# A change to a kernel

A Trainium2 kernel in raw Bass. Each change is traced through the code before it is run; then its result is given, and at the end why.

## The inputs

The reference program's inputs, by name, type and shape:

~~~text
x: float32 [16, 128, 256]
ctx_2048: float32 [16, 128, 512]
g_xattn: float32 [1]
g_ffn: float32 [1]
L0_xattn_Wq: float32 [256, 1024]
L0_xattn_Wkv: float32 [512, 2048]
L0_xattn_null_kv: float32 [2, 64]
L0_xattn_Wout: float32 [1024, 256]
L0_xattn_ln_scale: float32 [256]
L0_xattn_ln_bias: float32 [256]
L0_ffn_w_gate: float32 [768, 256]
L0_ffn_w_up: float32 [768, 256]
L0_ffn_w_down: float32 [256, 768]
~~~

## The kernel

This version passes the check below. Parts that the changes do not touch are left out, as marked.

~~~python
from contextlib import ExitStack
import concourse.bass as bass
from concourse import mybir
ALU = mybir.AluOpType
ACT = mybir.ActivationFunctionType
AX = mybir.AxisListType
F32 = mybir.dt.float32
F32R = mybir.dt.float32r
I16 = mybir.dt.int16
U16 = mybir.dt.uint16
I32 = mybir.dt.int32
P = 128
EPS_LN = 1e-5
EPS_OUT = 1e-6
QMAX = 32767.0
# ... lines 16 to 23 stand in the diff
        engine.wait_ge(sem, value)
class Chain:
    def __init__(self, engine, sem, per):
        self.engine, self.sem, self.per = engine, sem, per
    def start(self, call, done=0):
        self.base, self.k = call * self.per, done
    def count(self, ins):
        self.k += 1
        ins.then_inc(self.sem, 1)
    def wait(self):
        self.engine.wait_ge(self.sem, self.base + self.k)
    def link(self, ins):
        self.count(ins)
        self.wait()
    def end(self):
        assert self.k == self.per, (self.k, self.per)
def gated_cross_attention_ffn(nc, x, ctx, g_xattn, g_ffn, Wq, Wkv, null_kv, Wout, ln_scale, ln_bias,
                              w_gate, w_up, w_down, out):
    B, S, D = x.shape
# ... lines 43 to 46 left out
    I = w_gate.shape[0]
    GB = 2
    NG = B // GB
# ... lines 50 to 52 left out
    KI = I // P
    NT = B * S // P
# ... lines 55 to 58 left out
    PRO = (["X", "q0", "q2", "q4", "q6", "k0", "k2", "k4", "k6"] +
           ["V00", "V10", "V01", "X", "V11"])
    PRO_BEFORE = {2: 1, 4: 1, 5: 1, 6: 2, 7: 1, 8: 1, 9: 1}
    PLAN = ([["Q0"], ["Q1"], ["Q2"], ["Q3"], ["Q4"], ["Q5", "V00"], ["Q6", "V10"], ["Q7", "X"]],
            ["V01", "V11", "C", "W"])
    PLAN_PENULT = ([["Q0"], ["Q1"], ["Q2"], ["Q3"], ["Q4"], ["V00"], ["Q5"], ["Q6"]], ["V10", "W"])
    PLAN_FINAL = ([["V01"], ["V11"], ["Q7", "F0"], ["F1"], ["F2"], ["F3"], ["F4"], ["F5", "F6"]],
                  ["F7", "F8", "W"])
    BODY, PENULT, FINAL = ([u for step in steps + [tail] for u in step if u != "C"]
                           for steps, tail in (PLAN, PLAN_PENULT, PLAN_FINAL))
    LOOPED = NG - 2
    def units(g):
        if isinstance(g, str):
            return PRO, 0
        if isinstance(g, int) and g == NG - 1:
            return FINAL, len(PRO) + LOOPED * len(BODY) + len(PENULT)
        return (PENULT if isinstance(g, int) and g == LOOPED else BODY), g * len(BODY) + len(PRO)
    def plan(g):
        if isinstance(g, int) and g >= LOOPED:
# ... lines 78 to 85 left out
    def before(g, of_pro, of_body, of_penult):
        if isinstance(g, str):
            return 0
        if isinstance(g, int) and g > LOOPED:
            return of_pro + LOOPED * of_body + of_penult
        return g * of_body + of_pro
    def copied(g, pos):
        done = sum(map(by_scalar, units(g)[0][:pos + 1]))
        return before(g, *(sum(map(by_scalar, of)) for of in (PRO, BODY, PENULT))) + done
    def low_made(g, pos):
        return before(g, *(sum(map(by_vector_unit, of)) for of in (PRO, BODY, PENULT))) + sum(
            map(by_vector_unit, units(g)[0][:pos + 1]))
    def parity(g, pos):
        if isinstance(g, str) or isinstance(g, int):
            return (units(g)[1] + pos) % 2
        return (len(PRO) + pos) % 2
    def feeds(g):
        return not isinstance(g, int) or g < LOOPED
    x_t = x.rearrange("b s d -> s b d")
    out_t = out.rearrange("b s d -> s b d")
    x2_dram = nc.dram_tensor("x2_scratch", (B, S, D), F32, kind="Internal").ap()
    x2_t = x2_dram.rearrange("b s d -> s b d")
    keep, att, ffn = ExitStack(), ExitStack(), ExitStack()
    with keep:
        stack = [keep]
        def sb(name, shape, dt=F32):
            return stack[0].enter_context(nc.sbuf_tensor(name, shape, dt))
        def sem(name):
            return keep.enter_context(nc.semaphore(name))
        ident = sb("ident", [P, P])
        gates = sb("gates", [P, 2])
        mean_var = sb("mean_var", [P, NT, 2])
        x2_max = sb("x2_max", [P, NT])
        x2_min = sb("x2_min", [P, NT])
        pause = sb("pause", [P, 1])
        spare = sb("spare", [P, 1])
        small = sb("small", [P, 32])
        stack[0] = att
        wv = [sb(f"wv{i}", [P, KC, INNER], F32R) for i in range(2)]
        craw = sb("craw", [P, KC, TG])
        wk = [sb(f"wk{i}", [P, KC, INNER], F32R) for i in range(2)]
        wq = [sb(f"wq{i}", [P, KD, INNER], F32R) for i in range(2)]
        wout = [sb(f"wout{i}", [P, KF, D], F32R) for i in range(2)]
        fraw = sb("fraw", [P, 3, NBK, WBLOCK])
        fint = sb("fint", [P, NBK, WBLOCK], I16)
        fs = sb("fs", [P, 2, NBK])
        qk = sb("qk", [P, NS, 2 * GB, QW])
        v = sb("v", [P, GB, NS, P])
        xnT = [sb(f"xnT{i}", [P, KD, TG], F32R) for i in range(2)]
        ctxT = [sb(f"ctxT{i}", [P, KC, TG], F32R) for i in range(2)]
        nvb = sb("nvb", [P, DH])
        ncol = sb("ncol", [P, 2])
        gs = sb("gs", [P, D])
# ... lines 139 to 142 left out
        bn = sb("bn", [P, 4, 6])
        mv = sb("mv", [P, 4, 2])
        rs = sb("rs", [P, 8, 2])
        xa = sb("xa", [P, GB, D])
        xr = sb("xr", [P, GB, D])
# ... lines 148 to 163 left out
        HC = CH // 2
# ... lines 165 to 177 left out
        x2all = sb("x2all", [P, NT, D])
# ... lines 179 to 214 left out
        fa = sb("fa", [P, 4, NT])
        rs3 = sb("rs3", [P, 4, NT])
        amax = sb("amax", [P, 4, 2 * 4 * KI])
        row = sb("row", [P, P])
        ffn.close()
        bank = [keep.enter_context(nc.psum_tensor(f"bank{i}", [P, 512], F32)) for i in range(8)]
        score_bank = [[bank[0], bank[1]], [bank[2], bank[3]]]
        pt_bank, pv_bank = bank[4], bank[5]
        unit_bank = [bank[6], bank[7]]
        x_bank = [bank[i] for i in (2, 3, 4, 5, 1, 6, 7, 1)]
        stage_in = [sem(f"stage_in{i}") for i in range(NST)]
        wsplit_hi, wsplit_lo = sem("wsplit_hi"), sem("wsplit_lo")
        const_in, const_ready, null_ready = sem("const_in"), sem("const_ready"), sem("null_ready")
        ident_ready, ident_zero, tanh_done = sem("ident_ready"), sem("ident_zero"), sem("tanh_done")
        ctx_hi, ctx_lo = sem("ctx_hi"), sem("ctx_lo")
        x_in, ctx_in, xres_in, x2_out = sem("x_in"), sem("ctx_in"), sem("xres_in"), sem("x2_out")
        xn_ready = sem("xn_ready")
        unit_done, unit_hi, unit_lo, w_free = sem("unit_done"), sem("unit_hi"), sem("unit_lo"), sem("w_free")
        scores_done, max_done, exp_done = sem("scores_done"), sem("max_done"), sem("exp_done")
# ... lines 234 to 239 stand in the diff
        w_first, root_in, root_out = sem("w_first"), sem("root_in"), sem("root_out")
        fraw_in = [sem(f"fraw_in{i}") for i in range(3)]
        fint_ready, fw_ready = sem("fint_ready"), sem("fw_ready")
        gm_t, gm_1, scale_ready = sem("gm_t"), sem("gm_1"), sem("scale_ready")
        x2all_in, xaffine, xi_vector, xi_scalar = sem("x2all_in"), sem("xaffine"), sem("xi_vector"), sem("xi_scalar")
        xn2_ready, xt_done, xt_hi, xt_lo = sem("xn2_ready"), sem("xt_done"), sem("xt_hi"), sem("xt_lo")
        xt_lo_pool = sem("xt_lo_pool")
        gu_done, gu_out, gu_max = sem("gu_done"), sem("gu_out"), sem("gu_max")
        gi_ready, sg_ready, si_ready, p_ready = sem("gi_ready"), sem("sg_ready"), sem("si_ready"), sem("p_ready")
        gi_scalar = sem("gi_scalar")
        pi_scalar, pi_vector, ui_ready, o_ready = sem("pi_scalar"), sem("pi_vector"), sem("ui_ready"), sem("o_ready")
        ti_vector, ti_scalar, tu_ready = sem("ti_vector"), sem("ti_scalar"), sem("tu_ready")
        oi_vector, oi_scalar = sem("oi_vector"), sem("oi_scalar")
        oh_ready, ol_ready = sem("oh_ready"), sem("ol_ready")
        down_done, y_ready, y_last = sem("down_done"), sem("y_ready"), sem("y_last")
        xres_ld = [sem(f"xres_ld{i}") for i in range(2)]
        y_out = [sem(f"y_out{i}") for i in range(2)]
        y_out_last, xlast_in = sem("y_out_last"), sem("xlast_in")
# ... lines 258 to 351 left out
        def _(sp):
            sp.dma_start(xa[:, :, :], x_t[:, 0:GB, :]).then_inc(x_in, 16)
            for i, (_, src, _, fold) in enumerate(pieces):
                if i >= NST:
                    sp.wait_ge(wsplit_lo, i - NST + 1)
                sp.dma_start(stage_view(i, fold), src).then_inc(stage_in[i % NST], 16)
# ... lines 358 to 368 left out
            def group_dma(g):
                if feeds(g):
                    sp.wait_ge(unit_done, g * len(BODY) + len(PRO))
# ... lines 372 to 375 left out
                if not (isinstance(g, int) and g == 0):
                    sp.wait_ge(x2_ready, g)
                    sp.dma_start(x2_t[:, bass.ds((g - 1) * GB, GB), :], y[:, :, :]).then_inc(x2_out, 16)
                sp.dma_start(xr[:, :, :], x_t[:, bass.ds(g * GB, GB), :]).then_inc(xres_in, 16)
# ... lines 380 to 382 left out
            group_dma(NG - 2)
            group_dma(NG - 1)
            sp.wait_ge(unit_done, units(NG - 1)[1] + FINAL.index("Q7") + 1)
            sp.wait_ge(x2_out, 16 * (NG - 1))
            sp.dma_start(x2all[:, 0:(NG - 1) * GB, :], x2_t[:, 0:(NG - 1) * GB, :]).then_inc(x2all_in, 16)
            sp.wait_ge(x2_ready, NG + 1)
            sp.dma_start(x2_t[:, (NG - 1) * GB:, :], x2all[:, (NG - 1) * GB:, :]).then_inc(x2_out, 16)
            sp.wait_ge(x2_out, 16 * NG)
            sp.wait_ge(xt_done, NT // 2)
# ... lines 392 to 396 left out
            sp.dma_start(xlast[:, :, :, :].rearrange("p t b d -> p (t b) d"),
                         x2_t[:, NT - 4:, :]).then_inc(xlast_in, 16)
            for t in range(NT // 2):
# ... lines 400 to 408 left out
                if t + 2 < NT // 2 - 2:
# ... lines 410 to 414 left out
        def _(pe):
# ... lines 416 to 421 left out
            def unit(g, pos):
# ... lines 423 to 426 left out
                elif pos == 1 and not isinstance(g, str):
                    wait(pe, w_free, g)
                elif pos == 0 and isinstance(g, int) and g == NG - 1:
                    unit_read(g - 1, len(PENULT) - 2)
                elif not isinstance(g, str):
                    pe.wait_ge(unit_lo, low_made(g, -1))
                if kind[0] in "qk":
                    if kind == "q0":
                        unit_read(g, PRO.index("X"))
# ... lines 436 to 447 left out
                elif kind[0] == "Q":
# ... lines 449 to 451 left out
                    f = slice(c * P, (c + 1) * P)
# ... lines 453 to 459 left out
                elif kind[0] == "V":
                    b, h = int(kind[1]), int(kind[2])
                    if isinstance(g, str) and pos == PRO.index("V00"):
# ... lines 463 to 468 left out
                elif kind == "X":
                    n = (0 if pos == 0 else 1) if isinstance(g, str) else g + 2
                    if isinstance(g, str) and pos == 0:
                        pe.wait_ge(ident_ready, 1)
                    pe.wait_ge(xn_ready, n + 1)
                    for k in range(KD):
                        for b in range(GB):
                            last = nc.tensor.transpose(bk[:, k * TG + b * S:k * TG + (b + 1) * S],
                                                       xa[:, b, k * P:(k + 1) * P], ident[:, :])
                elif kind[0] == "F":
# ... lines 479 to 483 left out
                    for a in range(2):
                        for b in range(2):
                            src = ((2 * r + b) * D + a * P) if m < 2 else (b * I + (2 * r + a) * P)
                            last = nc.tensor.transpose(bk[:, (2 * a + b) * P:(2 * a + b + 1) * P],
                                                       wf[:, src:src + P], ident[:, :])
                else:
                    for b in range(GB):
                        last_group = isinstance(g, int) and g == NG - 1
# ... lines 492 to 501 left out
            def scores(g, c):
                if isinstance(g, int) and g == NG - 1 and f"Q{c}" in FINAL:
                    unit_read(g, FINAL.index(f"Q{c}"))
                wait(pe, exp_done, g * NS + c - 1)
                for b in range(GB):
                    for h in range(2):
                        rows = slice(h * DH, (h + 1) * DH)
# ... lines 509 to 511 left out
            def prob_transposes(g, c):
                pe.wait_ge(norm_done, g * NS + c + 1)
                wait(pe, pt_copied, g * NS + c)
                for u in range(4):
                    last = nc.tensor.transpose(pt_bank[:, u * P:(u + 1) * P], probs[:, c % 2, u, 0:S], ident[:, :])
                last.then_inc(pt_done, 1)
            def values(g, c):
# ... lines 519 to 521 left out
                for b in range(GB):
                    for h in range(2):
                        rows = slice(h * DH, (h + 1) * DH)
# ... lines 525 to 527 left out
            for pos in range(len(PRO)):
                unit("pro", pos)
                if PRO[pos] == "k6":
                    pe.wait_ge(null_ready, 1)
                    scores(0, 0)
            def group(g):
                final = isinstance(g, int) and g == NG - 1
                pos, (steps, tail) = 0, plan(g)
                for c in range(NS):
                    if c + 1 < NS:
                        scores(g, c + 1)
                    for _ in steps[c]:
# ... lines 540 to 554 left out
            group(NG - 2)
            group(NG - 1)
            def global_max(n):
                pe.wait_ge(gm_t, n + 1)
                nc.tensor.transpose(bank[0][:, 0:P], small[:, 0:1].to_broadcast([P, P]), ident[:, :]).then_inc(gm_1, 1)
            def keep_awake(count, rows, spare_bank):
                for _ in range(count):
                    mm(spare_bank[:, :], rows[:, 0:P], rows, start=True, stop=True)
            down_rows = wd[0][:, 0:2, :].rearrange("p j d -> p (j d)")
            def x_transposes(t):
                last_pair = t == NT // 2 - 1
                pe.wait_ge(xn2_ready, t + 1)
                if t == 5:
                    pe.wait_ge(x2_ready, NG)
                if last_pair:
                    pe.wait_ge(xi_scalar, 2)
                for k in range(KD):
                    for b in range(2):
                        src = xnlast[:, b, k * P:(k + 1) * P] if last_pair else x2all[:, 2 * t + b, k * P:(k + 1) * P]
                        last = nc.tensor.transpose(x_bank[t][:, (2 * k + b) * P:(2 * k + b + 1) * P], src, ident[:, :])
                last.then_inc(xt_done, 1)
            for t in range(NT // 2 - 2):
                x_transposes(t)
            pe.wait_ge(x2_ready, NG + 1)
# ... lines 579 to 581 left out
            def first_gates():
# ... lines 583 to 589 left out
                known, unknown = ((0, 0), (1, 0)), ((0, 1),)
                for t in range(2):
                    pe.wait_ge(xt_hi, t + 1)
                    products(0, known, slice(t * TG, (t + 1) * TG), t == 0, False)
                products(1, known, slice(0, 2 * TG), True, False)
                pe.wait_ge(xt_lo, 2)
                for n in range(2):
                    products(n, unknown, slice(0, 2 * TG), False, True).then_inc(gu_done, 1)
            first_gates()
            for m in range(2):
                for tg in range(4):
# ... lines 601 to 619 left out
                    if m == 0 and tg == 0:
                        x_transposes(NT // 2 - 2)
                        x_transposes(NT // 2 - 1)
# ... lines 623 to 649 left out
        def _(act):
            act_copy = ACT.Copy
            def high(dst, src, scale=1.0):
                return nc.scalar.activation(dst, src, act_copy, scale=scale)
            def split(g, pos):
                seq, first = units(g)
# ... lines 656 to 658 left out
                act.wait_ge(unit_done, first + pos + 1)
# ... lines 660 to 677 left out
            npos = [0]
            for i, (dst, _, f, fold) in enumerate(pieces):
                if i == 3:
                    ctx_high(0, 0)
                for _ in range(PRO_BEFORE.get(i, 0)):
                    split("pro", npos[0])
                    npos[0] += 1
# ... lines 685 to 688 left out
                high(dst[0], stage_view(i, fold), f).then_inc(wsplit_hi, 1)
            while npos[0] < len(PRO):
                split("pro", npos[0])
                if PRO[npos[0]] == "k6":
                    exps(0, 0)
                if PRO[npos[0]] == "V11":
                    ctx_high(1, PRO.index("V11") + 1)
                npos[0] += 1
            def group(g):
                final = isinstance(g, int) and g == NG - 1
                pos, (steps, tail) = 0, plan(g)
                for c in range(NS):
# ... lines 701 to 703 left out
                    for _ in steps[c]:
                        split(g, pos)
                        pos += 1
                    if c + 1 < NS and weights:
                        exps(g, c + 1)
                    if c:
                        out_high(g, c - 1)
                if not final:
                    exps(g + 1, 0)
                out_high(g, NS - 1)
                for u in tail:
                    if u == "C":
                        ctx_high(g + 2, units(g)[1] + BODY.index("V11") + 1)
                    else:
                        split(g, pos)
                        pos += 1
            group(0)
            with act.Fori(1, LOOPED) as g:
# ... lines 722 to 737 stand in the diff
                    act.wait_ge(x2all_in, 16)
                if t == 0 or last_pair:
                    act.wait_ge(xaffine, 2 if last_pair else 1)
                for b in range(2):
                    n = 2 * t + b
# ... lines 743 to 758 stand in the diff
                    act.wait_ge(xt_lo, t - 3)
                elif t > 5:
                    act.wait_ge(xt_lo_pool, t - 5)
                high(xi[:, t % 4, :, :], x_bank[t][:, :].rearrange("p (k s) -> p k s", k=KD),
                     small[:, 5:6]).then_inc(xi_scalar, 1)
            def x_high(t):
                if t < 2:
                    act.wait_ge(xi_vector, t + 1)
                else:
                    if t == 3:
                        act.wait_ge(xi_vector, 3)
                    else:
                        act.wait_ge(xi_scalar, 1 if t == 2 else t - 2)
                    high(xfloat(t), xi[:, t % 4, :, :])
                high(xT[0][:, :, t * TG:(t + 1) * TG], xi[:, t % 4, :, :]).then_inc(xt_hi, 1)
# ... lines 774 to 784 left out
            for n in range(4 * KI):
# ... lines 786 to 790 left out
                if n == 3:
                    x_normalise(NT // 2 - 1)
            act.wait_ge(gu_out, 1)
            nc.scalar.activation(spare[:, :], small[:, 4:5], ACT.Sigmoid)
            gate_c = gate[:, :, :].rearrange("p j t -> p (j t)")
            up_c = up[:, :, :].rearrange("p j t -> p (j t)")
            act.wait_ge(x2_out, 16 * NG)
            def sigmoid(q):
# ... lines 799 to 802 left out
                elif q >= 4:
# ... lines 804 to 836 left out
            def prepare(n):
# ... lines 838 to 840 left out
                elif not piece_kept(n):
# ... lines 842 to 851 left out
            act.wait_ge(scale_ready, 4)
            prepare(1)
            for n in range(4 * KI):
                if n + 3 < 4 * KI:
                    prepare(n + 3)
                rounded(act, n)
                tg, j = n // KI, n % KI
                if tg >= 2 and j == 0:
                    act.wait_ge(down_done, 4 * (tg - 1))
                high(oI[0][:, tg % 2, j, :], oint(n)).then_inc(oh_ready, 1)
        @block.vector
        def _(dve):
            V = nc.vector
            def low(dst, src, hi, f=1.0):
                if f == 1.0:
# ... lines 867 to 888 stand in the diff
                ln1.start(n)
                for b in range(GB):
                    last = V.bn_stats(bn[:, b, :], xa[:, b, :])
                ln1.link(last)
# ... lines 893 to 905 stand in the diff
                last.then_inc(xn_ready, 1)
            def split(g, pos):
                kind = units(g)[0][pos]
                bk = unit_bank[parity(g, pos)]
                if kind[0] == "V":
                    dve.wait_ge(unit_done, units(g)[1] + pos + 1)
                    heads = NS // 2 * 2
                    V.tensor_tensor(unit_view(kind, 0).rearrange("p (h d) -> p h d", h=heads),
                                    bk[:, :].rearrange("p (h d) -> p h d", h=heads),
                                    nvb[:, :].rearrange("p (o d) -> p o d", o=1).to_broadcast([P, heads, DH]),
                                    ALU.subtract).then_inc(unit_lo, 1)
                elif is_split(kind):
                    dve.wait_ge(unit_hi, copied(g, pos))
                    low(unit_view(kind, 1), unit_psum(kind, bk), unit_view(kind, 0)).then_inc(unit_lo, 1)
# ... lines 920 to 922 left out
            def attention_stats(g, dst):
# ... lines 924 to 926 left out
                dve.wait_ge(unit_done, number + pos + 1)
                ln2.start(g)
                for b in range(GB):
                    last = V.bn_stats(bn[:, 2 + b, :], bk[:, b * D:(b + 1) * D])
                ln2.count(last)
                maxima(g + 1, 1)
                ln2.wait()
                settle()
                for b in range(GB):
                    last = V.bn_aggr(mv[:, 2 + b, :], bn[:, 2 + b, :])
                ln2.link(last)
                wait(dve, x2_out, g * 16)
                for b in range(GB):
                    last = V.scalar_tensor_tensor(out=dst[:, b, :], in0=bk[:, b * D:(b + 1) * D],
# ... lines 941 to 952 stand in the diff
                    last = V.scalar_tensor_tensor(out=dst[:, b, :], in0=dst[:, b, :], scalar=rs[:, 4, b:b + 1],
                                                  in1=xr[:, b, :], op0=ALU.mult, op1=ALU.add)
                last.then_inc(x2_ready, 1)
            def x2_statistics(g, src):
                dve.wait_ge(x2_ready, g + 1)
                settle()
                ln3.start(g)
                for b in range(GB):
                    last = V.bn_stats(bn[:, 2 + b, :], src[:, b, :])
                ln3.link(last)
                settle()
                for b in range(GB):
                    last = V.bn_aggr(mv[:, 2 + b, :], bn[:, 2 + b, :])
                ln3.link(last)
                settle()
                V.tensor_copy(mean_var[:, bass.ds(g * GB, GB), :], mv[:, 2:4, :]).then_inc(x2_stats, 1)
            def x2_range(g, src):
                V.tensor_reduce(x2_max[:, bass.ds(g * GB, GB)], src, AX.X, ALU.max)
                V.tensor_reduce(x2_min[:, bass.ds(g * GB, GB)], src, AX.X, ALU.min).then_inc(x2_stats, 1)
# ... lines 972 to 979 left out
            def inverse_sums(g, c):
                wait(dve, exp_done, g * NS + c + 1)
                V.reciprocal(rinv[:, c % 2, :], rowsum[:, c % 2, :]).then_inc(rinv_done, 1)
# ... lines 983 to 986 left out
            def out_low(g, c):
                dve.wait_ge(ot_hi, g * NS + c + 1)
                V.scalar_tensor_tensor(out=oT[1][:, c, :], in0=value_bank(c)[:, 0:TG], scalar=ncol[:, 1:2],
                                       in1=oT[0][:, c, :].bitcast(F32), op0=ALU.add,
                                       op1=ALU.subtract).then_inc(ot_lo, 1)
            def weight_scales(m):
                dve.wait_ge(fraw_in[m], 16)
                wait(dve, fw_ready, m)
                w = fraw[:, m, :, :]
                V.tensor_reduce(fs[:, 0, :], w, AX.X, ALU.max, apply_absolute_value=True).then_inc(fchain, 1)
                dve.wait_ge(fchain, 3 * m + 1)
                V.tensor_scalar(fs[:, 0, :], fs[:, 0, :], 1.0 / WMAX, MIN_SCALE, ALU.mult, ALU.max).then_inc(fchain, 1)
                dve.wait_ge(fchain, 3 * m + 2)
                V.reciprocal(fs[:, 1, :], fs[:, 0, :]).then_inc(fchain, 1)
                dve.wait_ge(fchain, 3 * m + 3)
            def weight_integers(m):
                bc = fs[:, 1, :].rearrange("p (n o) -> p n o", o=1).to_broadcast([P, NBK, WBLOCK])
                V.tensor_tensor(fint[:, :, :], fraw[:, m, :, :], bc, ALU.mult).then_inc(fint_ready, 1)
            def weight_values(m):
                bc = fs[:, 0, :].rearrange("p (n o) -> p n o", o=1).to_broadcast([P, NBK, WBLOCK])
                dve.wait_ge(fint_ready, m + 1)
# ... lines 1008 to 1015 stand in the diff
                dve.wait_ge(prep_chain, 1)
                V.tensor_scalar(gs[:, :], gs[:, :], gates[:, 0:1], None, ALU.mult)
                V.tensor_scalar(gb[:, :], gb[:, :], gates[:, 0:1], None, ALU.mult).then_inc(const_ready, 1)
                V.tensor_scalar(nkw[:, :, 0:1], nkw[:, :, 0:1], ncol[:, 0:1], None, ALU.add).then_inc(prep_chain, 1)
                dve.wait_ge(prep_chain, 2)
                V.tensor_copy(qk[:, :, GB:2 * GB, S:QW],
                              nkw[:, :, :].rearrange("p (c b) t -> p c b t", b=GB)).then_inc(null_ready, 1)
            for i, (dst, _, f, fold) in enumerate(pieces):
                if i == 3:
                    ctx_low(0)
                for _ in range(PRO_BEFORE.get(i, 0)):
                    split("pro", npos[0])
                    npos[0] += 1
                if i == READY_K:
                    constants()
                dve.wait_ge(wsplit_hi, i + 1)
                low(dst[1], stage_view(i, fold), dst[0], f).then_inc(wsplit_lo, 1)
# ... lines 1033 to 1042 stand in the diff
                if PRO[npos[0]] == "k6":
                    maxima(0, 0)
                    inverse_sums(0, 0)
                if PRO[npos[0]] == "V11":
                    ctx_low(1)
                npos[0] += 1
            maxima(0, 1)
            dve.wait_ge(const_ready, 1)
            last2 = x2all[:, (NG - 1) * GB:, :]
            known = NT - GB
            fc = [9]
            def link(ins):
                fc[0] += 1
                ins.then_inc(fchain, 1)
                dve.wait_ge(fchain, fc[0])
            def s1(i):
                return small[:, i:i + 1]
            def scale_of_row(n, s, factor_q):
# ... lines 1061 to 1078 stand in the diff
            def group(g):
                peeled, final = isinstance(g, int), isinstance(g, int) and g == NG - 1
                first = peeled and g == 0
                pos, (steps, tail) = 0, plan(g)
# ... lines 1083 to 1100 stand in the diff
                    if first and 1 <= c < 4:
                        (weight_scales, weight_integers, weight_values)[c - 1](1)
                    if peeled and g == NG - 2 and 4 <= c < 7:
                        (weight_scales, weight_integers, weight_values)[c - 4](2)
                    weights = steps[c][0][0:1] == "F"
                    if c < NS - 1 and not weights:
                        inverse_sums(g, c + 1)
                    if c == NS - 1:
                        prob_copy(g, c)
                        out_low(g, c - 1)
                    for _ in steps[c]:
                        split(g, pos)
                        pos += 1
                    if c < NS - 1 and weights:
                        inverse_sums(g, c + 1)
                    if c < NS - 1:
                        prob_copy(g, c)
                    if 0 < c < NS - 1:
                        out_low(g, c - 1)
                if not final:
                    maxima(g + 1, 0)
                    inverse_sums(g + 1, 0)
                out_low(g, NS - 1)
                for u in tail:
                    if u == "C":
                        ctx_low(g + 2)
# ... lines 1127 to 1139 stand in the diff
            group(0)
            with dve.Fori(1, LOOPED) as g:
                group(g)
            group(NG - 2)
            group(NG - 1)
            g = NG - 1
            seq, number = units(g)
            pos = seq.index("W")
# ... lines 1148 to 1154 stand in the diff
                else:
                    dve.wait_ge(unit_done, number + pos + 1)
# ... lines 1157 to 1185 stand in the diff
            scale_of_row(0, 4, 1.0 / QMAX)
            link(V.reciprocal(s1(5), s1(4)))
            def x_rounded(t):
                dve.wait_ge(xt_done, t + 1)
                V.tensor_scalar(xi[:, t, :, :], x_bank[t][:, :].rearrange("p (k s) -> p k s", k=KD), s1(5), None,
                                ALU.mult).then_inc(xi_vector, 1)
            for t in range(2):
                x_rounded(t)
            x_offsets(slice(known, NT))
            def x_low(t):
                dve.wait_ge(xt_hi, t + 1)
                low(xT[1][:, :, t * TG:(t + 1) * TG], xi[:, t % 4, :, :],
                    xT[0][:, :, t * TG:(t + 1) * TG]).then_inc(xt_lo, 1)
            def gate_range(n):
                tg, j = n // KI, n % KI
                dve.wait_ge(gu_out, n + 2)
                src = gate[:, j:j + 2, tg * 512:(tg + 1) * 512]
                V.tensor_reduce(amax[:, 0, n:n + 2], src, AX.X, ALU.max)
                return V.tensor_reduce(amax[:, 0, 4 * KI + n:4 * KI + n + 2], src, AX.X, ALU.min, negate=True)
# ... lines 1205 to 1209 left out
            def scale_column(src):
                V.reduce_max(s1(0), src, AX.X).then_inc(gm_t, 1)
            def scale_values(n, factor_q, s, r, factor):
                scale_of_row(n, s, factor_q)
                link(V.reciprocal(s1(3), s1(s)))
                V.tensor_scalar(s1(r), s1(3), factor, None, ALU.mult).then_inc(scale_ready, 1)
            def scale(n, src, factor_q, s, r, factor):
                scale_column(src)
# ... lines 1218 to 1255 left out
            link(V.reciprocal(s1(3), s1(15)))
# ... lines 1257 to 1306 left out
            def finish(t):
# ... lines 1308 to 1313 left out
                for b in range(2):
                    last = V.scalar_tensor_tensor(out=yout[:, t % 2, b, :], in0=bank[(2 * t + b) % 8][:, 0:D],
                                                  scalar=s1(20), in1=xres[:, t % 2, b, :], op0=ALU.mult, op1=ALU.add)
# ... lines 1317 to 1322 left out
                    gate_again(remade(n + 4))
                if n + 2 < 4 * KI:
                    o_integers(n + 2)
                dve.wait_ge(oh_ready, n + 1)
                low(oI[1][:, tg % 2, j, :], oint(n), oI[0][:, tg % 2, j, :]).then_inc(ol_ready, 1)
                if tg >= 1 and j in (3, 5):
                    finish(2 * tg - 3 + j // 2)
            dve.wait_ge(xlast_in, 16)
            for n in range(NT - 4, NT):
                dve.wait_ge(down_done, n + 1)
                x_out = xlast[:, n // 2 % 2, n % 2, :]
                V.scalar_tensor_tensor(out=x_out, in0=bank[n % 8][:, 0:D], scalar=s1(20), in1=x_out, op0=ALU.mult,
                                       op1=ALU.add).then_inc(y_last, 1)
        @block.gpsimd
        def _(pool):
            G = nc.gpsimd
            row = lambda a: a.rearrange("(o n) -> o n", o=1)
            G.memset(ident[:, :], 0.0).then_inc(ident_zero, 1)
            pool.wait_ge(ident_zero, 1)
            G.affine_select(out=ident[:, :], in_=ident[:, :], compare_op=ALU.not_equal, fill=1.0, base=0,
                            pattern=[[-1, P]], channel_multiplier=1).then_inc(ident_ready, 1)
            pool.dma_start(gates[:, 0:1], row(g_xattn).to_broadcast([P, 1])).then_inc(const_in, 16)
            pool.dma_start(gates[:, 1:2], row(g_ffn).to_broadcast([P, 1])).then_inc(const_in, 16)
            pool.dma_start(gs[:, :], row(ln_scale).to_broadcast([P, D])).then_inc(const_in, 16)
            pool.dma_start(gb[:, :], row(ln_bias).to_broadcast([P, D])).then_inc(const_in, 16)
            pool.dma_start(nvb[:, :], null_kv[1:2, :].to_broadcast([P, DH])).then_inc(const_in, 16)
# ... lines 1349 to 1363 stand in the diff
                                        gb[:, :].rearrange("p (o d) -> p o d", o=1).to_broadcast([P, GB, D]),
                                        ALU.add).then_inc(xgb_ready, 1)
                    normalise(g, c)
                if not (isinstance(g, int) and g == NG - 1):
                    normalise(g + 1, 0)
            group(0)
            with pool.Fori(1, LOOPED) as g:
# ... lines 1371 to 1376 stand in the diff
                G.tensor_tensor(xT[1][:, :, t * TG:(t + 1) * TG], xfloat(t), hi.bitcast(F32),
                                ALU.subtract).then_inc(xt_lo_pool, 1)
            gate_c = gate[:, :, :].rearrange("p j t -> p (j t)")
            up_c = up[:, :, :].rearrange("p j t -> p (j t)")
            pool.wait_ge(scale_ready, 1)
            def gate_integers(q):
                if q >= GS:
                    pool.wait_ge(p_ready, q - GS + 1)
                n, src = (HC, gate_piece(q)) if q < 4 * KI else (1, small[:, 6:7])
                G.tensor_scalar(tgi[:, q % GS, 0:n], src, small[:, 11:12], 1.0, ALU.mult,
                                ALU.mult).then_inc(gi_ready, 1)
            def sigmoid_integers(q):
                n = HC if q < 4 * KI else 1
                pool.wait_ge(sg_ready, q + 1)
                G.tensor_scalar(tsi[:, q % GS, 0:n], tsg[:, q % 4, 0:n], 65536.0, 1.0, ALU.mult,
# ... lines 1392 to 1422 left out
~~~

## The check

Each version is built for the chip and then run in the instruction-level simulator with its race detector on. The run must end, and the outputs must be finite and agree with the reference within bounds. A version can fail by a data race, a semaphore race, a deadlock, NaN or inf, wrong values, a read of memory that it has not written, or a refusal by the build. The simulator fills memory that was never written with NaN and refuses most reads of bytes that still belong to an earlier tile. The race detector takes semaphore waits and drains, with what follows from them, as order. Queue order serves between TensorE's matmuls and transposes, except in the row-tile case below; on another engine it does not order a compute instruction's write after an earlier compute instruction's read, whatever the distance. It also counts as data races, when nothing orders them, two engines on one PSUM bank and 32-partition quadrant, reads included; two matmuls from different row tiles of one tiling mode into one bank and quadrant; and two Pool instructions in which different Q7 cores both read or both write the same 16 partitions, the cores being counted from each operand's start partition. A wait on an engine's compute instruction covers its earlier compute instructions. Most reads of SBUF or PSUM bytes last written under another tensor's name are refused, padding included.

## Change 1, to the kernel above

~~~diff
--- before.py
+++ after.py
@@ -16,8 +16,6 @@
 WMAX = 7.0
 WBLOCK = 32
 MIN_SCALE = 1e-12
-RSQRT_MAGIC = 1597463007.0
-NEWTON = 3
 TERMS = ((0, 0), (0, 1), (1, 0))
 def wait(engine, sem, value):
     if not isinstance(value, int) or value > 0:
@@ -234,6 +232,7 @@
         rinv_done, norm_done = sem("rinv_done"), sem("norm_done")
         pt_done, pt_copied = sem("pt_done"), sem("pt_copied")
         pv_done, ot_hi, ot_lo = sem("pv_done"), sem("ot_hi"), sem("ot_lo")
+        ln1_root, ln2_root = sem("ln1_root"), sem("ln2_root")
         ln1_chain, ln2_chain, ln3_chain = sem("ln1_chain"), sem("ln2_chain"), sem("ln3_chain")
         prep_chain, fchain = sem("prep_chain"), sem("fchain")
         xgb_ready, x2_ready, x2_stats = sem("xgb_ready"), sem("x2_ready"), sem("x2_stats")
@@ -722,16 +721,6 @@
                 group(g)
             group(NG - 2)
             group(NG - 1)
-            nc.scalar.activation(spare[:, :], ident[:, 0:1], ACT.Sqrt)
-            known = NT - GB
-            def root(k):
-                act.wait_ge(root_in, k + 1)
-                if k in (0, 3):
-                    cols = slice(0, known) if k == 0 else slice(known, NT)
-                    var, out_root = rs3[:, 1, cols], rs3[:, 2, cols]
-                else:
-                    var, out_root = rs[:, 5, k - 1:k], rs[:, 6, k - 1:k]
-                nc.scalar.activation(out_root, var, ACT.Sqrt).then_inc(root_out, 1)
             def x_normalise(t):
                 last_pair = t == NT // 2 - 1
                 if t == 0:
@@ -743,16 +732,8 @@
                     last = nc.scalar.activation(xnlast[:, b, :] if last_pair else x2all[:, n, :], x2all[:, n, :],
                                                 ACT.Identity, bias=fa[:, 3, n:n + 1], scale=rs3[:, 0, n:n + 1])
                 last.then_inc(xn2_ready, 1)
-            root(0)
-            x_normalise(0)
-            root(1)
-            for t in range(1, 4):
+            for t in range(7):
                 x_normalise(t)
-            root(2)
-            for t in range(4, 6):
-                x_normalise(t)
-            root(3)
-            x_normalise(6)
             def x_integers(t):
                 act.wait_ge(xt_done, t + 1)
                 if t in (4, 5):
@@ -867,22 +848,10 @@
                     return V.tensor_tensor(dst, src, hi.bitcast(F32), ALU.subtract)
                 return V.scalar_tensor_tensor(out=dst, in0=src, scalar=f, in1=hi.bitcast(F32), op0=ALU.mult,
                                               op1=ALU.subtract)
-            def rsqrt_start(link, var, r, eps):
-                link(V.tensor_scalar(r[1], var, eps, None, ALU.add))
-                link(V.tensor_scalar(r[0].bitcast(I32), r[1].bitcast(I32), -0.5, RSQRT_MAGIC, ALU.mult, ALU.add))
-                newton(link, r)
-            def newton(link, r):
-                link(V.scalar_tensor_tensor(out=r[2], in0=r[0], scalar=-0.5, in1=r[0], op0=ALU.mult, op1=ALU.mult))
-                link(V.tensor_tensor(r[2], r[2], r[1], ALU.mult))
-                link(V.scalar_tensor_tensor(out=r[0], in0=r[2], scalar=1.5, in1=r[0], op0=ALU.add, op1=ALU.mult))
-            def rsqrt_end(link, r):
-                for _ in range(NEWTON - 1):
-                    newton(link, r)
             def settle():
                 V.memset(pause[:, :], 0.0)
-            NRS = 2 + 3 * NEWTON
-            ln1 = Chain(dve, ln1_chain, 2 + NRS)
-            ln2 = Chain(dve, ln2_chain, 2 + NRS)
+            ln1 = Chain(dve, ln1_chain, 2)
+            ln2 = Chain(dve, ln2_chain, 2)
             ln3 = Chain(dve, ln3_chain, 2)
             def ln_stats(n):
                 dve.wait_ge(x_in, (n + 1) * 16)
@@ -893,13 +862,10 @@
                 settle()
                 for b in range(GB):
                     last = V.bn_aggr(mv[:, b, :], bn[:, b, :])
-                ln1.link(last)
-            def ln_rstd():
-                r = [rs[:, i, :] for i in range(3)]
-                rsqrt_start(ln1.link, mv[:, 0:2, 1], r, EPS_LN)
-                rsqrt_end(ln1.link, r)
+                ln1.count(last)
                 ln1.end()
-            def ln_apply():
+            def ln_apply(n):
+                dve.wait_ge(ln1_root, n + 1)
                 for b in range(GB):
                     last = V.tensor_scalar(xa[:, b, :], xa[:, b, :], mv[:, b, 0:1], rs[:, 0, b:b + 1],
                                            ALU.subtract, ALU.mult)
@@ -941,12 +907,9 @@
                                                   scalar=mv[:, 2 + b, 0:1], in1=gs[:, :],
                                                   op0=ALU.subtract, op1=ALU.mult)
                 last.then_inc(w_free, 1)
-            def attention_rstd(g):
-                ln2.start(g, 2)
-                rsqrt_start(ln2.link, mv[:, 2:4, 1], [rs[:, 4 + i, :] for i in range(3)], EPS_OUT)
+                ln2.end()
             def attention_norm(g, dst):
-                rsqrt_end(ln2.link, [rs[:, 4 + i, :] for i in range(3)])
-                ln2.end()
+                dve.wait_ge(ln2_root, g + 1)
                 dve.wait_ge(w_free, g + 1)
                 dve.wait_ge(xgb_ready, g + 1)
                 for b in range(GB):
@@ -1008,8 +971,7 @@
                 V.tensor_tensor(fraw[:, m, :, :], fint[:, :, :], bc, ALU.mult).then_inc(fw_ready, 1)
             V.memset(nkw[:, :, :], 0.0).then_inc(prep_chain, 1)
             ln_stats(0)
-            ln_rstd()
-            ln_apply()
+            ln_apply(0)
             npos = [0]
             def constants():
                 dve.wait_ge(tanh_done, 1)
@@ -1033,10 +995,8 @@
             while npos[0] < len(PRO):
                 if PRO[npos[0]] == "V00":
                     ln_stats(1)
-                elif PRO[npos[0]] == "V10":
-                    ln_rstd()
                 elif PRO[npos[0]] == "V01":
-                    ln_apply()
+                    ln_apply(1)
                 elif PRO[npos[0]] == "V11":
                     weight_scales(0)
                 split("pro", npos[0])
@@ -1061,18 +1021,13 @@
                 dve.wait_ge(gm_1, n + 1)
                 link(V.tensor_scalar(row[:, :], bank[0][:, 0:P], factor_q, MIN_SCALE, ALU.mult, ALU.max,
                                      accum_out=s1(s)))
-            def root_start(var, r, eps):
-                V.tensor_scalar(r[1], var, eps, None, ALU.add).then_inc(root_in, 1)
-            def root_end(k, r):
-                dve.wait_ge(root_out, k + 1)
-                link(V.reciprocal(r[0], r[2]))
-                newton(link, r)
+            def to_root(ins, k):
+                ins.then_inc(root_in, 1)
+                dve.wait_ge(root_in, k)
             def last_range(b):
                 n = (NG - 1) * GB + b
                 V.tensor_reduce(x2_max[:, n:n + 1], last2[:, b, :], AX.X, ALU.max)
                 return V.tensor_reduce(x2_min[:, n:n + 1], last2[:, b, :], AX.X, ALU.min)
-            def root_columns(cols):
-                return [rs3[:, i, cols] for i in range(3)]
             def x_offsets(cols):
                 V.scalar_tensor_tensor(out=fa[:, 3, cols], in0=mean_var[:, cols, 0], scalar=-1.0,
                                        in1=rs3[:, 0, cols], op0=ALU.mult, op1=ALU.mult).then_inc(xaffine, 1)
@@ -1083,18 +1038,14 @@
                 for c in range(NS):
                     if 1 <= c < NS - 1:
                         maxima(g, c + 1)
-                    if c == 1 and not first:
-                        attention_rstd(g - 1)
                     if c == 2 and not first:
                         attention_norm(g - 1, y)
                     if c == 3 and not first:
                         x2_statistics(g - 1, y[:, :, :])
                     if c == 4 and feeds(g):
                         ln_stats(g + 2)
-                    if c == 5 and feeds(g):
-                        ln_rstd()
                     if c == 6 and feeds(g):
-                        ln_apply()
+                        ln_apply(g + 2)
                     if first and c == 0:
                         weight_integers(0)
                         weight_values(0)
@@ -1127,13 +1078,10 @@
                         continue
                     split(g, pos)
                     pos += 1
-                    if u == "F8":
-                        dve.wait_ge(x2_stats, 2 * (NG - 1) - 1)
-                        root_start(mean_var[:, 0:known, 1], root_columns(slice(0, known)), EPS_LN)
                     if u in ("V01", "V10", "F8") and not first:
                         x2_range(g - 1, y[:, :, :])
                     if u == "F8":
-                        root_end(0, root_columns(slice(0, known)))
+                        dve.wait_ge(root_out, 1)
                         x_offsets(slice(0, known))
                 if not final:
                     attention_stats(g, y)
@@ -1148,7 +1096,6 @@
             dve.wait_ge(xgb_ready, NG)
             for b in range(GB):
                 n = g * GB + b
-                r = [rs[:, 4 + i, b:b + 1] for i in range(3)]
                 if b == 0:
                     dve.wait_ge(w_first, 1)
                     w_out = unit_bank[parity(g, pos)][:, 0:D]
@@ -1157,29 +1104,29 @@
                     w_out = bank[0][:, 0:D]
                 link(V.bn_stats(bn[:, 2 + b, :], w_out))
                 settle()
-                link(V.bn_aggr(mv[:, 2 + b, :], bn[:, 2 + b, :]))
-                root_start(mv[:, 2 + b, 1:2], r, EPS_OUT)
+                to_root(V.bn_aggr(mv[:, 2 + b, :], bn[:, 2 + b, :]), b + 1)
                 link(V.scalar_tensor_tensor(out=last2[:, b, :], in0=w_out, scalar=mv[:, 2 + b, 0:1], in1=gs[:, :],
                                             op0=ALU.subtract, op1=ALU.mult))
-                root_end(b + 1, r)
-                x2 = V.scalar_tensor_tensor(out=last2[:, b, :], in0=last2[:, b, :], scalar=r[0], in1=xr[:, b, :],
+                dve.wait_ge(root_out, b + 2)
+                x2 = V.scalar_tensor_tensor(out=last2[:, b, :], in0=last2[:, b, :], scalar=rs[:, 4, b:b + 1], in1=xr[:, b, :],
                                             op0=ALU.mult, op1=ALU.add)
                 x2.then_inc(x2_ready, 1)
                 dve.wait_ge(x2_ready, NG + b)
                 settle()
                 link(V.bn_stats(bn[:, b, :], last2[:, b, :]))
                 settle()
-                link(V.bn_aggr(mean_var[:, n, :], bn[:, b, :]))
+                mean_and_variance = V.bn_aggr(mean_var[:, n, :], bn[:, b, :])
                 if b == 0:
+                    link(mean_and_variance)
                     last_range(0)
+                else:
+                    to_root(mean_and_variance, 3)
             settle()
             dve.wait_ge(x2_stats, 2 * (NG - 1))
-            r = root_columns(slice(known, NT))
-            root_start(mean_var[:, known:, 1], r, EPS_LN)
             link(last_range(1))
             V.tensor_tensor(fa[:, 0, :], x2_max[:, :], mean_var[:, :, 0], ALU.subtract)
             link(V.tensor_tensor(fa[:, 1, :], mean_var[:, :, 0], x2_min[:, :], ALU.subtract))
-            root_end(3, r)
+            dve.wait_ge(root_out, 4)
             link(V.tensor_tensor(fa[:, 0, :], fa[:, 0, :], fa[:, 1, :], ALU.max))
             V.tensor_tensor_reduce(fa[:, 1, :], fa[:, 0, :], rs3[:, 0, :], 1.0, 0.0, ALU.mult, ALU.max,
                                    s1(0)).then_inc(gm_t, 1)
@@ -1349,15 +1296,29 @@
             with nc.allow_non_contiguous_dma(reason="one null key and value, 128 numbers"):
                 for h in range(2):
                     pool.dma_start(ncol[h * DH:(h + 1) * DH, :], null_kv.rearrange("t d -> d t")).then_inc(const_in, 16)
+            def root(dst, var, eps):
+                return G.tensor_scalar(dst, var, eps, -0.5, ALU.add, ALU.pow)
+            def ln_root(n):
+                pool.wait_ge(ln1_chain, 2 * n + 2)
+                root(rs[:, 0, :], mv[:, 0:2, 1], EPS_LN).then_inc(ln1_root, 1)
+            def attention_root(g):
+                pool.wait_ge(ln2_chain, 2 * g + 2)
+                root(rs[:, 4, :], mv[:, 2:4, 1], EPS_OUT).then_inc(ln2_root, 1)
             def normalise(g, c):
                 pool.wait_ge(rinv_done, g * NS + c + 1)
                 G.tensor_tensor(probs[:, c % 2, :, 0:S], probs[:, c % 2, :, 0:S],
                                 rinv[:, c % 2, :].rearrange("p (u o) -> p u o", o=1).to_broadcast([P, 4, S]),
                                 ALU.mult).then_inc(norm_done, 1)
+            ln_root(0)
             normalise(0, 0)
+            ln_root(1)
             pool.wait_ge(const_ready, 1)
             def group(g):
                 for c in range(1, NS):
+                    if c == 1 and not (isinstance(g, int) and g == 0):
+                        attention_root(g - 1)
+                    if c == 5 and feeds(g):
+                        ln_root(g + 2)
                     if c == 6:
                         pool.wait_ge(xres_in, 16 * (g + 1))
                         G.tensor_tensor(xr[:, :, :], xr[:, :, :],
@@ -1371,6 +1332,14 @@
                 group(g)
             group(NG - 2)
             group(NG - 1)
+            known = NT - GB
+            pool.wait_ge(x2_stats, 2 * (NG - 1) - 1)
+            root(rs3[:, 0, 0:known], mean_var[:, 0:known, 1], EPS_LN).then_inc(root_out, 1)
+            for b in range(GB):
+                pool.wait_ge(root_in, b + 1)
+                root(rs[:, 4, b:b + 1], mv[:, 2 + b, 1:2], EPS_OUT).then_inc(root_out, 1)
+            pool.wait_ge(root_in, 3)
+            root(rs3[:, 0, known:], mean_var[:, known:, 1], EPS_LN).then_inc(root_out, 1)
             for t in range(2, NT // 2):
                 pool.wait_ge(xt_hi, t + 1)
                 hi = xT[0][:, :, t * TG:(t + 1) * TG]
~~~

### Trace

**Step 1. Hunks in order.**
- Constants: `RSQRT_MAGIC` and `NEWTON` go.
- Semaphores: `ln1_root` and `ln2_root` are added.
- ACT: the Sqrt preload, `root(k)` and the interleaving go; one loop `for t in range(7)` remains.
- DVE helpers: the Newton code goes; `ln1` and `ln2` have per = 2.
- `ln_stats` ends with `count`; `ln_apply(n)` waits `ln1_root`.
- `attention_rstd` goes; `attention_norm` waits `ln2_root`.
- Prologue and `group`: the rstd calls go.
- `to_root` replaces `root_start`/`root_end`.
- Tail: waits on `root_out`.
- Pool: `root`, `ln_root`, `attention_root` and four closing roots write `rs` and `rs3`.

**Step 2. Do the chain counts match?** `ln1.start(0)` has base 0; `ln1.link(last)` gives 1 and `ln1.count(last)` gives 2, so `end()` sees 2 == 2. Pool's `pool.wait_ge(ln1_chain, 2 * n + 2)` asks 2, 4, and for n = 9 asks 20 = 9·2 + 2. For `ln2`, `count`, then `link`, then `end()` again gives 2. `attention_root(g-1)` asks 2(g−1)+2 = 2g, the total after `attention_stats(g-1)`. The counts agree on first, middle and last trips.

**Step 3. Can the prologue deadlock?** Pool runs `ln_root(0)`, `normalise(0, 0)`, `ln_root(1)`. The first needs `ln_stats(0)`, which DVE issues before `ln_apply(0)`. `normalise(0, 0)` needs `rinv_done` 1, from `inverse_sums(0, 0)` after k6. PRO_BEFORE sums to 8, so k6 (index 8) falls in the while loop. V00 (index 9) then calls `ln_stats(1)`, and V01 (index 11) calls `ln_apply(1)`, waiting `ln1_root` 2. Everything `ln_root(1)` follows on Pool is already supplied before index 11. The `const_ready` wait stands after `ln_root(1)`, so it cannot hold it. No cycle.

**Step 4. Can the group body deadlock?** At c = 1 Pool has passed `normalise(g, 0)`, fed by DVE's `inverse_sums(g + 1, 0)` of the previous group, before `attention_stats`. `attention_root(g-1)` then needs only the end of that group. DVE first needs it at c == 2. Meanwhile DVE's c = 0 and c = 1 need the printed `normalise(g, 0)` and, at c = 1, `normalise(g, 1)`, which comes right after the root. At c = 5 Pool has finished `normalise(g, 4)`, whose `rinv` DVE made at c = 3. `ln_root(g+2)` needs DVE's c = 4 `ln_stats`, issued before `inverse_sums(g, 5)`. DVE consumes at c == 6 with `ln1_root` ≥ g+3: values 1 and 2 from the prologue, then 3 for g = 0. For g = NG−2, `feeds` is false on both sides. The order is consistent.

**Step 5. Are rs and mv ordered?** Pool writes `rs[:, 0, :]` over values the previous `ln_apply` read. Its wait on the later `bn_aggr` covers the earlier DVE reads. DVE rewrites `mv[:, 0:2]` only after `ln_apply` has waited `ln1_root`, so Pool's read is done. DVE's own read of `mv[:, b, 0:1]` also follows, because Pool's increment follows `ln1_chain`. The rewrite of `bn[:, 0:2]` is covered the same way.

For `mv[:, 2:4]`, the next writer is `x2_statistics` at c == 3, after `attention_norm`'s `dve.wait_ge(ln2_root, g + 1)`. Its `tensor_copy` read is covered by `ln2.wait()` on a later instruction before the next `bn_aggr`. In the groups, `rs[:, 4, :]` is rewritten only after `ln2_chain` passes the reader.

**Step 6. Which removed links were also ordering other work?** `attention_norm` still waits `w_free` and `xgb_ready`. `x2_statistics` waits `x2_ready`, and its `bn[:, 2 + b]` write follows `ln2.link`. y is overwritten in `attention_stats` after `ln2.wait()`, which covers `x2_range`'s reads. The bodies of `maxima` and `prob_copy` are left out, so any reliance of theirs on the old links cannot be seen.

**Step 7. The final F8 handshake.** Before F8's `x2_range`, `x2_stats` counts NG−1 statistics and NG−2 ranges: 2NG−3 = 2(NG−1)−1. Pool waits for exactly that; its last increment is `tensor_copy` of group NG−2 at c == 3. `mean_var[:, 0:known, 1]` is therefore complete. DVE waits `root_out` 1 before `x_offsets`, and ACT waits `xaffine`, so its read of `rs3[:, 0, n]` follows Pool transitively. With eight pairs, t = 6 reaches n = 13 and `known` = 14: covered.

**Step 8. The last two blocks.** For b = 0, `bn_aggr` raises `root_in` to 1, Pool writes `rs[:, 4, 0:1]`, `root_out` is 2, and DVE waits b + 2 = 2. For b = 1 the values are 2, 3 and 3. Then `to_root(mean_and_variance, 3)` lets Pool write `rs3[:, 0, known:]`; `root_out` 4 precedes `tensor_tensor_reduce`. The b = 0 mean is linked, so both columns exist. `link` counts dynamically from 9, so fewer links disturb nothing. `fa[:, 0]` is covered by the following link on `fa[:, 1]`.

**Step 9. ACT without roots.** The seven `x_normalise` calls wait on `x2all_in` and `xaffine`. In DVE's tail `x_low` and `gate_range` wait on ACT work issued after this loop, but the loop itself waits on nothing that DVE's tail makes. The spelled-out use of `known` in ACT went with `root`; the remaining ACT lines are partly left out.

**Step 10. Operands and values.** Pool touches SBUF only, fp32, all from partition 0, so each core keeps its own 16 partitions. (var + eps)^−0.5 uses the same eps at each site as before. Whether Pool accepts `ALU.pow` is something the Trainium skill does not say.

**Step 11. Does Pool's rs3 write land on live bytes?** `rs3` is in the `ffn` stack, which may share addresses with `att`. Previously DVE wrote it after F8's split. Now Pool may write once `normalise(NG-1, 7)` is done, while the last `prob_transposes` and `values` still read `probs` and `v`. The layout lines are left out. `rs3` is used alongside `gs`, `xr` and `rs`, so it must avoid those, but `v`, `probs` and `qk` cannot be excluded. It stays a possible race, unproved.

**Step 12. Weighing.** Counts, handshakes and values all close on printed lines. The riskiest new access is Pool's early write of `rs3[:, 0, 0:known]`; its data order is closed by `dve.wait_ge(root_out, 1)`, its placement by no printed line. An unaccepted `pow` ranks after that. The forecast is a pass, with a data race as the chief alternative.

Verdict before the run: it passes the check (chance of passing: 68 in 100).

### Result

The version was refused by the build.

~~~text
AssertionError: tensor_scalar on nc.gpsimd: op0=add and op1=pow must each be one of bypass, add, subtract, mult, max, min, is_equal, is_gt, is_ge, is_le, is_lt, the Pool engine's TENSOR_SCALAR op set (neuron-cc: NCC_IXCG966 "Instruction engine check failed (Pool)"; a bit-vector op pair is a Vector-engine-only form there, NCC_IBIR766). not_equal and the bit-vector ops run on nc.vector.tensor_scalar; divide, pow, mod and abs_max on neither engine's tensor_scalar
  line 1283, in gated_cross_attention_ffn: @block.gpsimd
  line 1312, in _: ln_root(0)
  line 1303, in ln_root: root(rs[:, 0, :], mv[:, 0:2, 1], EPS_LN).then_inc(ln1_root, 1)
  line 1300, in root: return G.tensor_scalar(dst, var, eps, -0.5, ALU.add, ALU.pow)
~~~

## Trying a fix

The build stops at `ln_root(0)`: the new `root` calls `G.tensor_scalar` with `ALU.add` and `ALU.pow`, and the message lists no pow for Pool, while it names neither engine's `tensor_scalar` as taking pow. Step 10 left this open. All roots pass through that line, so the five other call sites carry the same fault. The repair tried here gives the inverse root from `add` and `mult`, still on Pool, so that Vector and Scalar stay free of it. The magic-number start and three Newton rounds do that, each intermediate result counted and waited for. Step 11's doubt is met as well: the first closing root now also writes `rs3` rows 1 and 2, so its wait asks `x2_stats` for 2(NG-1), which comes after F8's split, as before the change.

~~~diff
--- before.py
+++ after.py
@@ -17,4 +17,6 @@
 WBLOCK = 32
 MIN_SCALE = 1e-12
+RSQRT_MAGIC = 1597463007.0
+NEWTON = 3
 TERMS = ((0, 0), (0, 1), (1, 0))
 def wait(engine, sem, value):
@@ -234,4 +236,5 @@
         pv_done, ot_hi, ot_lo = sem("pv_done"), sem("ot_hi"), sem("ot_lo")
         ln1_root, ln2_root = sem("ln1_root"), sem("ln2_root")
+        ln1_newton, ln2_newton, end_newton = sem("ln1_newton"), sem("ln2_newton"), sem("end_newton")
         ln1_chain, ln2_chain, ln3_chain = sem("ln1_chain"), sem("ln2_chain"), sem("ln3_chain")
         prep_chain, fchain = sem("prep_chain"), sem("fchain")
@@ -1297,12 +1300,25 @@
                 for h in range(2):
                     pool.dma_start(ncol[h * DH:(h + 1) * DH, :], null_kv.rearrange("t d -> d t")).then_inc(const_in, 16)
-            def root(dst, var, eps):
-                return G.tensor_scalar(dst, var, eps, -0.5, ALU.add, ALU.pow)
+            newton1, newton2, newton3 = [Chain(pool, s, 1 + 4 * NEWTON) for s in (ln1_newton, ln2_newton, end_newton)]
+            def root(chain, call, r, var, eps):
+                chain.start(call)
+                chain.link(G.tensor_scalar(r[1], var, eps, 1.0, ALU.add, ALU.mult))
+                chain.link(G.tensor_scalar(r[0].bitcast(I32), r[1].bitcast(I32), -0.5, RSQRT_MAGIC,
+                                           ALU.mult, ALU.add))
+                for i in range(NEWTON):
+                    chain.link(G.tensor_tensor(r[2], r[0], r[0], ALU.mult))
+                    chain.link(G.tensor_tensor(r[2], r[2], r[1], ALU.mult))
+                    chain.link(G.tensor_scalar(r[2], r[2], -0.5, 1.5, ALU.mult, ALU.add))
+                    last = G.tensor_tensor(r[0], r[0], r[2], ALU.mult)
+                    if i < NEWTON - 1:
+                        chain.link(last)
+                chain.end()
+                return last
             def ln_root(n):
                 pool.wait_ge(ln1_chain, 2 * n + 2)
-                root(rs[:, 0, :], mv[:, 0:2, 1], EPS_LN).then_inc(ln1_root, 1)
+                root(newton1, n, [rs[:, i, :] for i in range(3)], mv[:, 0:2, 1], EPS_LN).then_inc(ln1_root, 1)
             def attention_root(g):
                 pool.wait_ge(ln2_chain, 2 * g + 2)
-                root(rs[:, 4, :], mv[:, 2:4, 1], EPS_OUT).then_inc(ln2_root, 1)
+                root(newton2, g, [rs[:, 4 + i, :] for i in range(3)], mv[:, 2:4, 1], EPS_OUT).then_inc(ln2_root, 1)
             def normalise(g, c):
                 pool.wait_ge(rinv_done, g * NS + c + 1)
@@ -1334,11 +1350,14 @@
             group(NG - 1)
             known = NT - GB
-            pool.wait_ge(x2_stats, 2 * (NG - 1) - 1)
-            root(rs3[:, 0, 0:known], mean_var[:, 0:known, 1], EPS_LN).then_inc(root_out, 1)
+            pool.wait_ge(x2_stats, 2 * (NG - 1))
+            root(newton3, 0, [rs3[:, i, 0:known] for i in range(3)], mean_var[:, 0:known, 1],
+                 EPS_LN).then_inc(root_out, 1)
             for b in range(GB):
                 pool.wait_ge(root_in, b + 1)
-                root(rs[:, 4, b:b + 1], mv[:, 2 + b, 1:2], EPS_OUT).then_inc(root_out, 1)
+                root(newton3, b + 1, [rs[:, 4 + i, b:b + 1] for i in range(3)], mv[:, 2 + b, 1:2],
+                     EPS_OUT).then_inc(root_out, 1)
             pool.wait_ge(root_in, 3)
-            root(rs3[:, 0, known:], mean_var[:, known:, 1], EPS_LN).then_inc(root_out, 1)
+            root(newton3, 3, [rs3[:, i, known:] for i in range(3)], mean_var[:, known:, 1],
+                 EPS_LN).then_inc(root_out, 1)
             for t in range(2, NT // 2):
                 pool.wait_ge(xt_hi, t + 1)
~~~

Every operation is now in Pool's printed set. Each root makes 2 + 9 + 2 = 13 counted steps, which is 1 + 4·3, and its last product raises the old result semaphore. Scratch rows are reused only after Vector has waited for the previous root. The `x2_stats` wait is met before Vector waits for `root_out`. Risks are the int32 form on Pool, three more semaphores and hidden placement faults; a pass is more likely. Chance of passing: 76 in 100.

The patched version passed the check.

The passing run confirms that Pool accepts `root` built from `add` and `mult`, int32 seed included, and that values stay within bounds; the patched version was not run on a chip. The patch cures the refusal and keeps the roots on Pool, but gives up the one-instruction root for fourteen. "the five other call sites" is false: `root` has five calls, so four others. The later `x2_stats` wait gives up overlap with F8's `x2_range` and was not tested alone.

## Why change 1 failed

The rule that decides the case comes from the message: an engine's `tensor_scalar` takes only a fixed set of operations, and `pow` is in neither Pool's nor VectorE's. Issuing the same pair from VectorE would therefore be refused too. Before the change the printed roots were safe because they took only `add` and `mult` on VectorE, or ScalarE's `Sqrt` with a reciprocal and one Newton step.

On a chip. The build refuses this version, so no program exists and nothing reaches a chip.

The trace in hindsight. Step 10 reached the deciding place and left it open: "Whether Pool accepts `ALU.pow`". Step 12 carried this as a minor risk, ranked below a possible race over `rs3`, although a refusal would be certain on every schedule. Its sentence that the values "all close on printed lines" is false: they rest on `pow`, which no printed line shows Pool to accept. The printed code gave a warning: before the change the inverse square roots used a bit-level seed with Newton steps, or a ScalarE `Sqrt` followed by a reciprocal and one Newton step, and no printed `tensor_scalar` used `pow`. That is a hint, not proof; the list itself appears only in the message.

The race of step 11 was no ground for the result. The patched version lets Pool write `rs3` only once `x2_stats` reaches `2 * (NG - 1)`, after F8's split. Because that wait restores the later time of the write, the pass does not settle whether the earlier write would have raced.

The chain counts of step 2 agree with the patched version, which leaves `ln1` and `ln2` at 2. Its n = 9 is never reached: with the eight pairs of step 7 there are eight groups, so n ends at 7.

To carry over. When a change puts an operation on an engine's instruction that the kernel has not used there before, settle whether that instruction form on that engine takes the operation before tracing semaphores; an open answer is a refusal risk, and no order of semaphores removes it.
